# A change to a kernel

A Trainium2 kernel in raw Bass. Each change is traced through the code before it is run; then its result is given, and at the end why.

## The inputs

From the reference program:

~~~python
kernel_name = 'mk_vit_tower_d1_tok_img512_r4_5cf681'
~~~

The reference program's inputs, by name, type and shape:

~~~text
x: float32 [64, 3, 224, 224]
L0_tok_conv_w: float32 [768, 128]
L0_tok_conv_b: float32 [128]
L0_tok_cls_token: float32 [1, 1, 128]
L0_tok_pos_embed: float32 [1, 197, 128]
L0_tok_ln1_w: float32 [4, 128]
L0_tok_ln1_b: float32 [4, 128]
L0_tok_qkv_w: float32 [4, 128, 384]
L0_tok_qkv_b: float32 [4, 384]
L0_tok_proj_w: float32 [4, 128, 128]
L0_tok_proj_b: float32 [4, 128]
L0_tok_ln2_w: float32 [4, 128]
L0_tok_ln2_b: float32 [4, 128]
L0_tok_fc1_w: float32 [4, 128, 256]
L0_tok_fc1_b: float32 [4, 256]
L0_tok_fc2_w: float32 [4, 256, 128]
L0_tok_fc2_b: float32 [4, 128]
L0_tok_norm_w: float32 [128]
L0_tok_norm_b: float32 [128]
L0_attn_Wq: float32 [128, 128]
L0_attn_Wk: float32 [128, 128]
L0_attn_Wv: float32 [128, 128]
L0_attn_Wo: float32 [128, 128]
L0_attn_decay_logit: float32 []
L0_attn_out_scale: float32 []
L0_ffn_attn_norm_w: float32 [128]
L0_ffn_wq: float32 [128, 128]
L0_ffn_wk: float32 [128, 128]
L0_ffn_wv: float32 [128, 128]
L0_ffn_wo: float32 [128, 128]
L0_ffn_ffn_norm_w: float32 [128]
L0_ffn_router_w: float32 [128, 8]
L0_ffn_w1: float32 [8, 128, 512]
L0_ffn_w2: float32 [8, 512, 128]
~~~

## The kernel

This version passes the check below. Parts that the changes do not touch are left out, as marked.

~~~python
from contextlib import ExitStack
import numpy as np
import concourse.bass as bass
from concourse import mybir
F32 = mybir.dt.float32
F32R = mybir.dt.float32r
I32 = mybir.dt.int32
U32 = mybir.dt.uint32
ACT = mybir.ActivationFunctionType
ALU = mybir.AluOpType
AX = mybir.AxisListType.X
P = 128
D = 128
B = 64
IMG = 224
PATCH = 16
GRID = IMG // PATCH
NTOK = GRID * GRID + 1
NPAD = NTOK + 1
BOTH = 2 * NPAD
TILES = ((0, P), (P, NTOK - P))
LAYERS = 4
HEADS = 8
NPAIR = HEADS // 2
HD = D // HEADS
STRIP = 2 * HD
# ... lines 27 to 31 left out
EPS = 1e-5
SCALE = HD ** -0.5
GROUPS = (0, 1)
SLOTS = (0, 1, 2, 3)
ROUNDS = B // len(SLOTS)
HALF = PATCH // 2
# ... lines 38 to 43 stand in the diff
L_WV = L_WK + D
L_WP = L_WV + D
L_W1 = L_WP + D
L_W2 = L_W1 + HID
L_BV = L_W2 + HC * D
L_BP = L_BV + D
L_B2 = L_BP + D
L_LN1 = L_B2 + D
L_LN2 = L_LN1 + 2
L_BQ = L_LN2 + 2
# ... lines 54 to 71 left out
C_COS = C_POS + NTOK
C_SIN = C_COS + NPAD
C_FW1 = C_SIN + NPAD
C_FW2 = C_FW1 + 1
C_CONVB = C_FW2 + 1
C_CLS = C_CONVB + 1
C_DECAY = C_CLS + 1
C_SCALE = C_DECAY + 1
C_N = C_SCALE + 1
NORMS = 2 * LAYERS + 5
TURNS = 2 * LAYERS + 3
ATTNS = LAYERS + 1
# ... lines 84 to 101 stand in the diff
    out = [rest[int(k)].pop(0) for k in ORDER[order]]
    assert rest == [[], []]
    return out
def steps(names, layer, group):
    return [(name, layer, group) for name in names]
def make_schedule():
    out = steps(("embed", "embed_turn"), 0, 0) + steps(("embed", "embed_turn"), 0, 1) + steps(FRONT, 0, 0)
    for l in range(LAYERS):
        out += weave("layer", steps(BACK, l, 0), steps(FRONT, l, 1))
        if l + 1 < LAYERS:
            out += weave("layer", steps(BACK, l, 1), steps(FRONT, l + 1, 0))
    out += weave("retention", steps(RETENTION, 0, 0), steps(BACK, LAYERS - 1, 1))
    out += weave("rope", steps(ROPE_FRONT, ROPE, 0), steps(RETENTION, 0, 1))
    out += weave("last", steps(ROPE_BACK, ROPE, 0), steps(ROPE_FRONT, ROPE, 1))
    return out + steps(ROPE_BACK, ROPE, 1)
SCHEDULE = make_schedule()
def slots_of(group):
    return (2 * group, 2 * group + 1)
def nth(start, n, s):
    return start + (2 * n + s % 2 + 1)
def build(nc, x, tower_w, const_w, sel_w, w1, w2, out):
    with ExitStack() as ctx:
        def sb(name, shape, dt=F32):
            return ctx.enter_context(nc.sbuf_tensor(name, shape, dt))
        def per_slot(name, shape, dt=F32):
            return [sb(f"{name}{s}", shape, dt) for s in SLOTS]
        def sem(name):
            return ctx.enter_context(nc.semaphore(name))
        def per_group(name):
            return [sem(f"{name}_g{g}") for g in GROUPS]
        tw = sb("tw", [P, LAYERS, L_N])
        cw = sb("cw", [P, C_N])
        up_w = sb("up_w", [P, FF])
        down_w = sb("down_w", [P, FC, D])
# ... lines 136 to 142 stand in the diff
        expert_i = sb("expert_i", [P, EXPERTS], I32)
        expert_f = sb("expert_f", [P, EXPERTS])
        mhalf = sb("mhalf", [P, 2])
        eps2 = sb("eps2", [P, 2])
        carrier = sb("carrier", [P, 20])
        lnd = sb("lnd", [P, 6])
        prob = per_slot("prob", [P, 2 * NPAIR * BOTH])
        h = per_slot("h", [P, 2, D])
        hh = per_slot("hh", [P, 2, D])
        yn = per_slot("yn", [P, 2, D])
        yT = per_slot("yT", [P, NPAD])
        oT = per_slot("oT", [P, NTOK])
        work = per_slot("work", [P, 2, BOTH])
        qk_hi = per_slot("qk_hi", [P, 2, NPAD], F32R)
        qk_lo = per_slot("qk_lo", [P, 2, NPAD], F32R)
# ... lines 158 to 165 stand in the diff
        rstd = per_slot("rstd", [P, 2])
        logit = per_slot("logit", [P, 2, EXPERTS])
        top = per_slot("top", [P, 2, EXPERTS])
        topi = per_slot("topi", [P, 2, EXPERTS], U32)
        topf = per_slot("topf", [P, 2, 2])
        gap = per_slot("gap", [P, 2])
        second = per_slot("second", [P, 2])
        den = per_slot("den", [P, 2])
        gate = per_slot("gate", [P, 2, 2])
        gates = per_slot("gates", [P, 2, EXPERTS])
        gates2 = per_slot("gates2", [P, 2, EXPERTS])
        def img(s):
            return prob[s][:, 0:GRID * IMG].rearrange("p (g w) -> p g w", w=IMG)
        def prob_of(s, t):
            n = NPAIR * BOTH
            return prob[s][:, t * n:(t + 1) * n].rearrange("p (u b) -> p u b", b=BOTH)
        psum = ctx.enter_context(nc.psum_tensor("psum", [P, 8, 512], F32))
        def bank(s, j):
            return psum[:, 2 * s + j, :]
        def pair_in(s, j):
            return bank(s, j)[:, 0:BOTH]
# ... lines 187 to 209 left out
        hi_ready = per_group("hi_ready")
        lo_ready = per_group("lo_ready")
        v_padded = per_group("v_padded")
        stacked = per_group("stacked")
        q_masked = per_group("q_masked")
        k_stacked = per_group("k_stacked")
# ... lines 216 to 222 stand in the diff
        summed = per_group("summed")
        attended = per_group("attended")
        den_ready = per_group("den_ready")
        oT_ready = per_group("oT_ready")
        proj_ready = per_group("proj_ready")
        bias_added = per_group("bias_added")
# ... lines 229 to 256 left out
        def _(sp):
            def load_images(rnd, g):
                for s in slots_of(g):
                    for c in range(3):
                        src = x[bass.ds(rnd * len(SLOTS) + s, 1), c, :, :].rearrange(
                            "o (g py) w -> py (o g) w", py=PATCH)
                        lo, hi = c * PATCH, (c + 1) * PATCH
                        sp.dma_start(img(s)[lo:hi, :, :], src).then_inc(img_loaded[g], 16)
# ... lines 265 to 271 left out
            sp.dma_start(prob[3][:, 0:4 * NPAIR * P], sel_w[:, :]).then_inc(const_loaded, 16)
            sp.dma_start(cw[:, :], const_w[:, :]).then_inc(const_loaded, 16)
# ... lines 274 to 306 left out
        def _(pe):
            mm = nc.tensor.matmul
# ... lines 309 to 311 left out
            with pe.Fori(0, ROUNDS) as i:
# ... lines 313 to 315 left out
                attns = pe.snap(i * (2 * ATTNS))
                halves = pe.snap(i * (2 * ATTNS * 2))
                eighths = pe.snap(i * (2 * ATTNS * 8))
# ... lines 319 to 325 left out
                def embed(l, g):
# ... lines 327 to 333 left out
                def embed_turn(l, g):
# ... lines 335 to 340 left out
                def turn(g, n):
                    for s in slots_of(g):
                        pe.wait_ge(normed[g], nth(norms, n, s))
                        for t, (t0, m) in enumerate(TILES):
                            last = nc.tensor.transpose(bank(s, 1)[:, t0:t0 + m], yn[s][0:m, t, :], ident[0:m, 0:m])
                        last.then_inc(turned[g], 1)
                def proj(l, g):
                    for s in slots_of(g):
                        pe.wait_ge(yT_ready[g], nth(turns, 2 * l, s))
                        mm(bank(s, 0)[:, 0:NPAD], weights(l, L_WQ), yT[s][:, :], start=True, stop=True)
                        mm(bank(s, 0)[:, NPAD:BOTH], weights(l, L_WK), yT[s][:, :], start=True,
                           stop=True).then_inc(qk_ready[g], 1)
                        to_tokens(s, 1, yT[s], weights(l, L_WV)).then_inc(v_ready[g], 1)
                def stack(l, g, half):
                    for s in slots_of(g):
                        if half == 0:
                            pe.wait_ge(lo_ready[g], nth(attns, l, s))
                        for j in range(2):
                            if half == 0 and j == 1:
                                pe.wait_ge(v_padded[g], nth(attns, l, s))
                            if half == 1:
                                read = (q_masked, k_stacked)[j]
                                pe.wait_ge(read[g], nth(halves, 2 * l, s))
                            for c in range(2):
                                dst = bank(s, j)[:, c * NPAD:(c + 1) * NPAD]
                                mm(dst, sel[:, 2 * j, 2 * half + c, :], qk_hi[s][:, j, :], start=True, stop=False)
# ... lines 367 to 398 stand in the diff
                        t, u = divmod(n, NPAIR)
# ... lines 400 to 413 stand in the diff
                            for u in range(NPAIR):
                                last = mm(bank(s, j)[STRIP * u:STRIP * (u + 1), 0:NTOK], values(t, m, par, u),
                                          prob_of(s, t)[0:m, u, par * NPAD:par * NPAD + NTOK],
                                          start=(t == par == 0), stop=(t == par == 1))
                    return last
                def sums(l, g):
                    for s in slots_of(g):
                        pe.wait_ge(prob_ready[g], nth(eighths, 8 * l + 7, s))
                        if l == ROPE:
                            pe.wait_ge(causal_done[g], nth(once * 2, 1, s))
                        weighted(s, 1, lambda t, m, par, u: den_ones[0:m, par, :]).then_inc(summed[g], 1)
                def attend(l, g):
                    for s in slots_of(g):
                        weighted(s, 0, lambda t, m, par, u: vpad[s][0:m, t, u, 48 * par:48 * par + STRIP]
                                 ).then_inc(attended[g], 1)
                def out_proj(l, g):
                    w = weights(l, L_WP) if l < LAYERS else cw[:, C_FWO:C_FWO + D]
                    for s in slots_of(g):
                        pe.wait_ge(oT_ready[g], nth(attns, l, s))
                        to_tokens(s, 0, oT[s], w).then_inc(proj_ready[g], 1)
                def up(l, g):
# ... lines 435 to 440 left out
                def down(l, g):
# ... lines 442 to 449 left out
                def ret_proj(l, g):
                    for s in slots_of(g):
                        pe.wait_ge(yT_ready[g], nth(turns, T_RET, s))
# ... lines 453 to 455 left out
                        to_tokens(s, 1, yT[s], cw[:, C_RV:C_RV + D]).then_inc(ret_qkv[g], 1)
                def ret_scores(l, g):
# ... lines 458 to 464 left out
                def ret_read(l, g):
# ... lines 466 to 471 left out
                def ret_out(l, g):
                    for s in slots_of(g):
                        pe.wait_ge(ret_turned[g], nth(once, 0, s))
                        to_tokens(s, 0, oT[s], cw[:, C_RO:C_RO + D]).then_inc(ret_ready[g], 1)
                def rope_proj(l, g):
                    for s in slots_of(g):
                        pe.wait_ge(yT_ready[g], nth(turns, T_RMS1, s))
                        for j, cols in enumerate(((C_FWQ, C_FWQS), (C_FWK, C_FWKS))):
                            for k, col in enumerate(cols):
                                last = mm(bank(s, j)[:, k * NPAD:(k + 1) * NPAD], cw[:, col:col + D], yT[s][:, :],
                                          start=True, stop=True)
                        last.then_inc(qk_ready[g], 1)
                def rope_v(l, g):
                    for s in slots_of(g):
                        pe.wait_ge(cos_done[g], nth(once, 0, s))
                        to_tokens(s, 1, yT[s], cw[:, C_FWV:C_FWV + D]).then_inc(v_ready[g], 1)
                def logits(l, g):
                    for s in slots_of(g):
                        pe.wait_ge(yT_ready[g], nth(turns, T_RMS2, s))
                        for t, (t0, m) in enumerate(TILES):
                            last = mm(bank(s, 1)[0:m, t * EXPERTS:(t + 1) * EXPERTS], yT[s][:, t0:t0 + m],
# ... lines 493 to 509 stand in the diff
                        part[name](l, g)
                with pe.Fori(0, EXPERTS) as e:
                    expert = pe.snap((i * EXPERTS + e) * 2)
                    added = pe.snap((i * (EXPERTS + 1) + e) * 2)
                    load_n = pe.snap((i * EXPERTS + e) * 16 + 16)
                    pe.wait_ge(up_loaded, load_n)
                    for s in SLOTS:
                        pe.wait_ge(ex_added[s // 2], nth(added, 0, s))
                        for c in range(FC):
                            last = mm(bank(s, c // 2)[:, c % 2 * NPAD:c % 2 * NPAD + NTOK],
                                      up_w[:, c * P:(c + 1) * P], yT[s][:, 0:NTOK], start=True, stop=True)
                        last.then_inc(ex_up[s // 2], 1)
                    pe.wait_ge(down_loaded, load_n)
                    for s in SLOTS:
                        pe.wait_ge(ex_gelu[s // 2], nth(expert, 0, s))
                        for t, (t0, m) in enumerate(TILES):
                            for c in range(FC):
                                last = mm(bank(s, 0)[0:m, t * D:(t + 1) * D],
                                          work[s][:, c // 2, c % 2 * NPAD + t0:c % 2 * NPAD + t0 + m],
# ... lines 529 to 531 left out
        def _(act):
# ... lines 533 to 539 left out
            with act.Fori(0, ROUNDS) as i:
                once = act.snap(i * 2)
                turns = act.snap(i * (2 * TURNS))
                attns = act.snap(i * (2 * ATTNS))
                halves = act.snap(i * (2 * ATTNS * 2))
                eighths = act.snap(i * (2 * ATTNS * 8))
                layers = act.snap(i * (2 * LAYERS))
                def to_yT(g, n, scale=None, bias=None):
                    kw = {k: v for k, v in (("scale", scale), ("bias", bias)) if v is not None}
                    for s in slots_of(g):
                        act.wait_ge(turned[g], nth(turns, n, s))
                        run(yT[s][:, 0:NTOK], bank(s, 1)[:, 0:NTOK], ACT.Identity if kw else ACT.Copy,
                            **kw).then_inc(yT_ready[g], 1)
                def column(l, c):
                    return tw[:, l, c:c + 1]
                def hi(l, g):
                    for s in slots_of(g):
                        act.wait_ge(qk_ready[g], nth(attns, l, s))
# ... lines 558 to 561 left out
                def rope_hi(l, g):
# ... lines 563 to 566 left out
                def mask_q(l, g, half):
                    for s in slots_of(g):
                        act.wait_ge(stacked[g], nth(halves, 2 * l + half, s))
                        for par in range(2):
                            rows = slice(64 * par, 64 * par + 64)
                            last = run(q_mask[s][rows, 2 * half:2 * half + 2, par, :],
                                       pair_in(s, 0)[rows, :].rearrange("p (c n) -> p c n", c=2), ACT.Copy)
                        last.then_inc(q_masked[g], 1)
                def exps(l, g, k):
                    for n in (2 * k, 2 * k + 1):
                        t, u = divmod(n, NPAIR)
                        m = TILES[t][1]
                        for s in slots_of(g):
                            act.wait_ge(scores_ready[g], nth(eighths, 8 * l + n, s))
                            run(prob_of(s, t)[0:m, u, :], pair_in(s, u % 2)[0:m, :], ACT.Exp,
                                scale=SCALE).then_inc(prob_ready[g], 1)
                def gelu(l, g):
                    for s in slots_of(g):
                        act.wait_ge(up_ready[g], nth(layers, l, s))
                        for c in range(HC):
                            cols = slice(c * NPAD, c * NPAD + NTOK)
                            last = run(work[s][:, 0, cols], bank(s, 0)[:, cols], ACT.Gelu, bias=column(l, L_B1 + c))
                        last.then_inc(gelu_ready[g], 1)
                def ret_keep_qk(l, g):
                    for s in slots_of(g):
                        act.wait_ge(ret_qkv[g], nth(once, 0, s))
                        run(work[s][:, 0, :].rearrange("p (j n) -> p j n", j=2)[:, :, 0:NTOK],
                            pair_in(s, 0).rearrange("p (j n) -> p j n", j=2)[:, :, 0:NTOK],
                            ACT.Copy).then_inc(ret_qk[g], 1)
                def ret_turn(l, g):
                    for s in slots_of(g):
                        act.wait_ge(ret_sum[g], nth(once, 0, s))
                        run(oT[s][:, :], bank(s, 1)[:, 0:NTOK], ACT.Copy).then_inc(ret_turned[g], 1)
                def second_gate(l, g):
                    for s in slots_of(g):
# ... lines 602 to 615 stand in the diff
                        part[name](l, g)
                with act.Fori(0, EXPERTS) as e:
                    expert = act.snap((i * EXPERTS + e) * 2)
                    for s in SLOTS:
                        act.wait_ge(ex_up[s // 2], nth(expert, 0, s))
                        run(work[s][:, :, :].rearrange("p a (c n) -> p a c n", c=2)[:, :, :, 0:NTOK],
                            psum[:, 2 * s:2 * s + 2, 0:BOTH].rearrange("p a (c n) -> p a c n", c=2)[:, :, :, 0:NTOK],
                            ACT.Gelu).then_inc(ex_gelu[s // 2], 1)
        @block.gpsimd
        def _(pool):
            for s in SLOTS:
                first = 4 * NPAIR * P if s == SLOTS[-1] else 0
                last = nc.gpsimd.memset(prob[s][:, first:], 0.0)
            last.then_inc(pool_set, 1)
            for s in SLOTS:
                for a in (hh, yn, yT, stats, mv, ve, gap, gates, gates2, logit, den, second, vpad, topf, gate, top,
                          rstd, work):
                    nc.gpsimd.memset(a[s][:], 0.0)
                nc.gpsimd.memset(h[s][:, :, :], 0.0).then_inc(h_free[s // 2], 32)
# ... lines 635 to 640 stand in the diff
            for par in range(2):
                nc.gpsimd.memset(den_ones[:, par, par * HD:(par + 1) * HD], 1.0)
            for t, (t0, _) in enumerate(TILES):
                nc.gpsimd.iota(work[1][:, 0, t * NPAD:(t + 1) * NPAD].bitcast(I32), pattern=[[-1, NPAD]], base=t0 - 1,
                               channel_multiplier=1)
# ... lines 646 to 655 stand in the diff
            pool.wait_ge(act_set, 3)
            for t, (t0, _) in enumerate(TILES):
                last = nc.gpsimd.affine_select(out=decay_t[:, t, :], in_=decay_t[:, t, :], pattern=[[-1, NPAD]],
                                               compare_op=ALU.is_gt, fill=0.0, base=t0, channel_multiplier=1)
            last.then_inc(pool_set, 1)
            with pool.Fori(0, ROUNDS) as i:
                once = pool.snap(i * 2)
                norms = pool.snap(i * (2 * NORMS))
                eighths = pool.snap(i * (2 * ATTNS * 8))
                def invert(g, n, rms=False):
                    for s in slots_of(g):
                        pool.wait_ge(moments[g], nth(norms, n, s))
                        nc.gpsimd.tensor_tensor(ve[s][:, :], ve[s][:, :] if rms else mv[s][:, :, 1], eps2[:, :],
                                                ALU.add).then_inc(eps_added[g], 1)
# ... lines 670 to 680 left out
                def cut(l, g, t):
                    if l != ROPE:
                        return
                    t0, m = TILES[t]
                    for s in slots_of(g):
                        pool.wait_ge(prob_ready[g], nth(eighths, 8 * l + 4 * t + NPAIR - 1, s))
# ... lines 687 to 689 left out
                        nc.gpsimd.affine_select(out=p, in_=p, pattern=[[0, HEADS], [1, NPAD]],
                                                compare_op=ALU.is_ge, fill=0.0, base=-t0,
                                                channel_multiplier=-1).then_inc(causal_done[g], 1)
                def sum_up(l, g):
                    for s in slots_of(g):
                        pool.wait_ge(normed[g], nth(norms, N_RMS2, s))
                        for t, (_, m) in enumerate(TILES):
                            last = nc.gpsimd.tensor_tensor(h[s][0:m, t, :], h[s][0:m, t, :], hh[s][0:m, t, :],
                                                           ALU.add)
                        last.then_inc(sum_ready[g], 1)
                part = {
                    "stat": lambda l, g: invert(g, 2 * l), "stat2": lambda l, g: invert(g, 2 * l + 1),
                    "norm": lambda l, g: add_row(l, g, 2 * l, L_BP, bias_added),
                    "norm2": lambda l, g: add_row(l, g, 2 * l + 1, L_B2, mlp_bias),
                    "final_stat": lambda l, g: invert(g, N_FINAL), "ret_stat": lambda l, g: invert(g, N_RET),
                    "x_stat": lambda l, g: invert(g, N_X), "rms1_stat": lambda l, g: invert(g, N_RMS1, True),
                    "rms2_stat": lambda l, g: invert(g, N_RMS2, True),
                    "scores1": lambda l, g: cut(l, g, 0), "scores3": lambda l, g: cut(l, g, 1),
                    "rms2_norm": sum_up,
                }
                for name, l, g in SCHEDULE:
                    if name in part:
                        part[name](l, g)
        @block.vector
        def _(dve):
            v = nc.vector
            cleared = (neg_max, q_mask)
# ... lines 717 to 724 stand in the diff
                    v.memset(a[s][:].bitcast(U32), 0)
            dve.wait_ge(const_loaded, 48)
            v.tensor_copy(sel[:, :, :, :].rearrange("p a u n -> p (a u n)"),
                          prob[3][:, 0:4 * NPAIR * P]).then_inc(dve_set, 1)
            v.tensor_scalar(cw[:, C_POS + 1:C_POS + NTOK], cw[:, C_POS + 1:C_POS + NTOK], cw[:, C_CONVB:C_CONVB + 1],
                            None, ALU.add)
            v.tensor_scalar(cw[:, C_POS:C_POS + 1], cw[:, C_POS:C_POS + 1], cw[:, C_CLS:C_CLS + 1], None, ALU.add)
            v.tensor_scalar(lnd[:, 0:1], cw[:, C_DECAY:C_DECAY + 1], -1.0, None, ALU.mult).then_inc(dve_set, 1)
            dve.wait_ge(dve_set, 2)
            v.tensor_scalar(lnd[:, 4:5], lnd[:, 0:1], 0.0, None, ALU.max)
            v.tensor_tensor(lnd[:, 1:2], lnd[:, 0:1], cw[:, C_DECAY:C_DECAY + 1], ALU.min).then_inc(dve_set, 1)
# ... lines 736 to 738 left out
            v.tensor_scalar(decay_t[:, :, :].rearrange("p t n -> p (t n)"), work[1][:, 0, :].bitcast(I32), 0.0, None,
                            ALU.max).then_inc(dve_set, 1)
            dve.wait_ge(pool_set, 4)
            with dve.Fori(0, ROUNDS) as i:
# ... lines 743 to 745 left out
                attns = dve.snap(i * (2 * ATTNS))
                halves = dve.snap(i * (2 * ATTNS * 2))
                eighths = dve.snap(i * (2 * ATTNS * 8))
# ... lines 749 to 751 left out
                def embed(l, g):
                    for s in slots_of(g):
                        dve.wait_ge(patches[g], nth(once, 0, s))
                        v.tensor_copy(oT[s][:, 0:1], cw[:, C_POS:C_POS + 1])
                        v.tensor_tensor(oT[s][:, 1:NTOK], bank(s, 0)[:, 0:NTOK - 1], cw[:, C_POS + 1:C_POS + NTOK],
                                        ALU.add).then_inc(embedded[g], 1)
                def embed_turn(l, g):
# ... lines 759 to 764 left out
                def moments_of(g, src, n, ready, nth_ready, rms=False):
# ... lines 766 to 776 left out
                    if rms:
                        for s in slots_of(g):
                            dve.wait_ge(mean_ready[g], nth(twice, (N_RMS1, N_RMS2).index(n), s))
                            for t, (_, m) in enumerate(TILES):
                                last = v.scalar_tensor_tensor(ve[s][0:m, t:t + 1], mv[s][0:m, t, 0:1],
                                                              mv[s][0:m, t, 0:1], mv[s][0:m, t, 1:2], ALU.mult,
                                                              ALU.add)
                            last.then_inc(moments[g], 1)
                def apply(g, src, dst, n, rms=False):
                    for s in slots_of(g):
                        dve.wait_ge(rstd_ready[g], nth(norms, n, s))
                        for t, (_, m) in enumerate(TILES):
                            if rms:
                                last = v.tensor_scalar(dst[s][0:m, t, :], src[s][0:m, t, :], rstd[s][0:m, t:t + 1],
                                                       None, ALU.mult)
                            else:
                                last = v.tensor_scalar(dst[s][0:m, t, :], src[s][0:m, t, :], mv[s][0:m, t, 0:1],
                                                       rstd[s][0:m, t:t + 1], ALU.subtract, ALU.mult)
                        last.then_inc(normed[g], 1)
                def stat(l, g):
                    if l == 0:
                        moments_of(g, h, 0, h_start, (once, 0))
                    else:
                        moments_of(g, h, 2 * l, mlp_added, (layers, l - 1))
# ... lines 801 to 807 stand in the diff
                        for j, c in enumerate((L_BQ, L_BK)):
                            last = v.scalar_tensor_tensor(qk_lo[s][:, j, :], bank(s, 0)[:, j * NPAD:(j + 1) * NPAD],
                                                          tw[:, l, c:c + 1], qk_hi[s][:, j, :].bitcast(F32), ALU.add,
                                                          ALU.subtract)
                        last.then_inc(lo_ready[g], 1)
                        dve.wait_ge(v_ready[g], nth(attns, l, s))
                        for t, (_, m) in enumerate(TILES):
                            dst, src = heads_apart(s, t, m)
                            last = v.tensor_tensor(dst, src, bias[0:m], ALU.add)
                        last.then_inc(v_padded[g], 1)
                def rope_rotate(l, g):
                    for s in slots_of(g):
                        dve.wait_ge(qk_ready[g], nth(attns, ROPE, s))
                        for j in range(2):
                            cols = slice(j * NPAD, (j + 1) * NPAD)
                            v.tensor_tensor(work[s][:, 0, cols], bank(s, j)[:, 0:NPAD], cw[:, C_COS:C_COS + NPAD],
                                            ALU.mult)
                            last = v.tensor_tensor(work[s][:, 1, cols], bank(s, j)[:, NPAD:BOTH],
                                                   cw[:, C_SIN:C_SIN + NPAD], ALU.mult)
                        last.then_inc(cos_done[g], 1)
                    for s in slots_of(g):
                        dve.wait_ge(cos_done[g], nth(once, 0, s))
                        v.tensor_tensor(work[s][:, 0, :], work[s][:, 0, :], work[s][:, 1, :],
                                        ALU.add).then_inc(rotated[g], 1)
                def rope_values(l, g):
                    for s in slots_of(g):
                        dve.wait_ge(hi_ready[g], nth(attns, ROPE, s))
                        v.tensor_tensor(qk_lo[s][:, :, :], work[s][:, 0, :].rearrange("p (j n) -> p j n", j=2),
                                        qk_hi[s][:, :, :].bitcast(F32), ALU.subtract).then_inc(lo_ready[g], 1)
                        dve.wait_ge(v_ready[g], nth(attns, ROPE, s))
                        for t, (_, m) in enumerate(TILES):
                            last = v.tensor_copy(*heads_apart(s, t, m))
                        last.then_inc(v_padded[g], 1)
# ... lines 841 to 862 stand in the diff
                        v.reciprocal(yT[s][:, 0:NTOK], bank(s, 1)[:, 0:NTOK]).then_inc(den_ready[g], 1)
                def normalise(l, g):
                    for s in slots_of(g):
                        dve.wait_ge(den_ready[g], nth(attns, l, s))
                        dve.wait_ge(attended[g], nth(attns, l, s))
                        v.tensor_tensor(oT[s][:, :], bank(s, 0)[:, 0:NTOK], yT[s][:, 0:NTOK],
                                        ALU.mult).then_inc(oT_ready[g], 1)
                def add_tokens(s, dst, j):
                    for t, (_, m) in enumerate(TILES):
                        last = v.tensor_tensor(dst[s][0:m, t, :], bank(s, j)[0:m, t * D:(t + 1) * D],
                                               dst[s][0:m, t, :], ALU.add)
                    return last
                def add_attention(l, g):
                    for s in slots_of(g):
                        if l < LAYERS:
                            dve.wait_ge(bias_added[g], nth(layers, l, s))
                        dve.wait_ge(proj_ready[g], nth(attns, l, s))
                        add_tokens(s, h if l < LAYERS else hh, 0).then_inc(attn_added[g], 1)
                def add_mlp(l, g):
# ... lines 882 to 885 left out
                def final_scale(l, g):
# ... lines 887 to 919 left out
                def route(l, g):
# ... lines 921 to 954 left out
                    for s in slots_of(g):
                        linked(6, s)
                        for dst, k in ((gates2, 1), (gates, 0)):
                            for t in range(2):
                                last = v.tensor_scalar(dst[s][:, t, :], expert_f[:, :], topf[s][:, t, k:k + 1],
                                                       gate[s][:, t, k:k + 1], ALU.is_equal, ALU.mult)
                        link(7, s, last)
                    for s in slots_of(g):
                        linked(7, s)
                        link(8, s, v.tensor_tensor(gates[s][:, :, :], gates[s][:, :, :], gates2[s][:, :, :], ALU.add))
                    for s in slots_of(g):
                        linked(8, s)
                        dve.wait_ge(sum_ready[g], nth(once, 0, s))
# ... lines 968 to 980 stand in the diff
                    "ret_norm": lambda l, g: apply(g, h, yn, N_RET), "ret_proj": ret_keep_v, "ret_scores": ret_weigh,
                    "ret_out": ret_add, "x_stat": lambda l, g: moments_of(g, h, N_X, ret_added, (once, 0)),
                    "x_norm": lambda l, g: apply(g, h, hh, N_X),
                    "rms1_stat": lambda l, g: moments_of(g, hh, N_RMS1, normed, (norms, N_X), rms=True),
                    "rms1_norm": lambda l, g: apply(g, hh, yn, N_RMS1, rms=True), "rope_proj": rope_rotate,
                    "rope_turn": rope_values,
                    "rms2_stat": lambda l, g: moments_of(g, hh, N_RMS2, attn_added, (attns, ROPE), rms=True),
                    "rms2_norm": lambda l, g: apply(g, hh, yn, N_RMS2, rms=True), "route": route,
# ... lines 989 to 992 left out
                with dve.Fori(0, EXPERTS) as e:
                    expert = dve.snap((i * EXPERTS + e) * 2)
                    added = dve.snap((i * (EXPERTS + 1) + e) * 2)
                    for s in SLOTS:
                        dve.wait_ge(ex_added[s // 2], nth(added, 0, s))
                        dve.wait_ge(ex_down[s // 2], nth(expert, 0, s))
                        for t, (_, m) in enumerate(TILES):
# ... lines 1000 to 1023 left out
def kernel(**inputs):
# ... lines 1025 to 1027 left out
    def rows(v):
        return np.broadcast_to(np.asarray(v).reshape(1, -1), (P, np.asarray(v).size))
# ... lines 1030 to 1057 left out
~~~

## The check

Each version is built for the chip and then run in the instruction-level simulator with its race detector on. The run must end, and the outputs must be finite and agree with the reference within bounds. A version can fail by a data race, a semaphore race, a deadlock, NaN or inf, wrong values, a read of memory that it has not written, or a refusal by the build. The simulator fills memory that was never written with NaN and refuses most reads of bytes that still belong to an earlier tile. The race detector takes semaphore waits and drains, with what follows from them, as order. Queue order serves between TensorE's matmuls and transposes, except in the row-tile case below; on another engine it does not order a compute instruction's write after an earlier compute instruction's read, whatever the distance. It also counts as data races, when nothing orders them, two engines on one PSUM bank and 32-partition quadrant, reads included; two matmuls from different row tiles of one tiling mode into one bank and quadrant; and two Pool instructions in which different Q7 cores both read or both write the same 16 partitions, the cores being counted from each operand's start partition. A wait on an engine's compute instruction covers its earlier compute instructions. Most reads of SBUF or PSUM bytes last written under another tensor's name are refused, padding included.

## Change 1, to the kernel above

~~~diff
--- before.py
+++ after.py
@@ -38,6 +38,7 @@
 XROWS = 3 * PATCH
 XSHIFT = 64
 MASKED = -1.0e30
+MAXROW = 3 * HD
 VSTEP = 80
 L_WQ = 0
 L_WK = L_WQ + D
@@ -84,18 +85,21 @@
 ROPE = LAYERS
 N_FINAL, N_RET, N_X, N_RMS1, N_RMS2 = range(2 * LAYERS, NORMS)
 T_RET, T_RMS1, T_RMS2 = range(2 * LAYERS, TURNS)
-FRONT = ("stat", "norm", "proj", "stack0", "stack1", "rows0", "rows1", "rows2", "rows3", "place")
-BACK = ("scores0", "scores1", "scores2", "scores3", "sums", "attend", "out", "stat2", "norm2", "up", "down")
-RETENTION = ("final_stat", "final_norm", "final_scale", "ret_stat", "ret_norm", "ret_proj", "ret_scores",
+FRONT = ("stat", "norm", "turn", "proj", "split", "stack0", "stack1", "rows0", "rows1", "rows2", "rows3", "rows4",
+         "rows5", "rows6", "rows7", "place")
+BACK = ("scores0", "scores1", "scores2", "scores3", "sums", "invert", "attend", "normalise", "out", "add", "stat2",
+        "norm2", "turn2", "up", "down", "add2")
+RETENTION = ("final_stat", "final_norm", "final_scale", "ret_stat", "ret_norm", "ret_turn", "ret_proj", "ret_scores",
              "ret_read", "ret_out")
-ROPE_FRONT = ("x_stat", "x_norm", "rms1_stat", "rms1_norm", "rope_proj", "rope_turn", "stack0", "stack1",
-              "rows0", "rows1", "rows2", "rows3", "place")
-ROPE_BACK = ("scores0", "scores1", "scores2", "scores3", "sums", "attend", "out", "rms2_stat", "rms2_norm", "route")
+ROPE_FRONT = ("x_stat", "x_norm", "rms1_stat", "rms1_norm", "rms1_turn", "rope_proj", "rope_turn", "stack0",
+              "stack1", "rows0", "rows1", "rows2", "rows3", "rows4", "rows5", "rows6", "rows7", "place")
+ROPE_BACK = ("scores0", "scores1", "scores2", "scores3", "sums", "invert", "attend", "normalise", "out", "add",
+             "rms2_stat", "rms2_norm", "rms2_turn", "route")
 ORDER = {
-    "layer": "010101010101010101010",
-    "retention": "10101010101101010101",
-    "rope": "0101001010010101001010",
-    "last": "10101011010101011010101",
+    "layer": "01011011010010011001101100110100",
+    "retention": "10101010110011110101101011",
+    "rope": "0101000101001101001000010010",
+    "last": "10101011101001001001111011001101",
 }
 def weave(order, a, b):
     rest = [list(a), list(b)]
@@ -136,7 +140,8 @@
         ident = sb("ident", [P, P])
         ident_r = sb("ident_r", [P, P], F32R)
         sel = sb("sel", [P, 4, NPAIR, P], F32R)
-        sel_row = sb("sel_row", [P, NPAIR, P], F32R)
+        own_parts = sb("own_parts", [P, 2, NPAIR])
+        own_max = sb("own_max", [P, NPAIR])
         causal_r = sb("causal_r", [P, 2, NPAD], F32R)
         den_ones = sb("den_ones", [P, 2, STRIP])
         decay_t = sb("decay_t", [P, 2, NPAD])
@@ -158,8 +163,7 @@
         k_st = per_slot("k_st", [P, NPAIR, NPAD], F32R)
         q_mask = per_slot("q_mask", [P, NPAIR, 2, NPAD], F32R)
         vpad = per_slot("vpad", [P, 2, NPAIR, VSTEP])
-        neg_max = per_slot("neg_max", [P, 12 + P], F32R)
-        maxT = per_slot("maxT", [P, BOTH], F32R)
+        neg_max = per_slot("neg_max", [P, 2, P], F32R)
         stats = per_slot("stats", [P, 2, 6])
         mv = per_slot("mv", [P, 2, 2])
         ve = per_slot("ve", [P, 2])
@@ -216,7 +220,7 @@
         rows_ready = per_group("rows_ready")
         max_ready = per_group("max_ready")
         max_placed = per_group("max_placed")
-        maxT_ready = per_group("maxT_ready")
+        max_in_q = per_group("max_in_q")
         scores_ready = per_group("scores_ready")
         prob_ready = per_group("prob_ready")
         causal_done = per_group("causal_done")
@@ -367,32 +371,29 @@
                                 last = mm(dst, sel[:, 2 * j + 1, 2 * half + c, :], qk_lo[s][:, j, :], start=False,
                                           stop=True)
                         last.then_inc(stacked[g], 1)
-                def rows(l, g, k):
-                    for n in (2 * k, 2 * k + 1):
-                        t, u = divmod(n, NPAIR)
-                        t0, m = TILES[t]
-                        for s in slots_of(g):
-                            if n == 0:
-                                pe.wait_ge(q_masked[g], nth(halves, 2 * l + 1, s))
-                                pe.wait_ge(k_stacked[g], nth(halves, 2 * l + 1, s))
-                            if n >= 2:
-                                pe.wait_ge(max_ready[g], nth(eighths, 8 * l + n - 2, s))
-                            for par in range(2):
-                                dst = bank(s, u % 2)[0:m, par * NPAD:(par + 1) * NPAD]
-                                if l == ROPE:
-                                    mm(dst, ident_r[:, 0:m], causal_r[:, t, :], start=True, stop=False)
-                                last = mm(dst, q_mask[s][:, u, par, t0:t0 + m], k_st[s][:, u, :],
-                                          start=(l != ROPE), stop=True)
-                            last.then_inc(rows_ready[g], 1)
+                def rows(l, g, n):
+                    t, u = divmod(n, NPAIR)
+                    t0, m = TILES[t]
+                    for s in slots_of(g):
+                        if n == 0:
+                            pe.wait_ge(q_masked[g], nth(halves, 2 * l + 1, s))
+                            pe.wait_ge(k_stacked[g], nth(halves, 2 * l + 1, s))
+                        if n >= 2:
+                            pe.wait_ge(max_ready[g], nth(eighths, 8 * l + n - 2, s))
+                        for par in range(2):
+                            dst = bank(s, u % 2)[0:m, par * NPAD:(par + 1) * NPAD]
+                            if l == ROPE:
+                                mm(dst, ident_r[:, 0:m], causal_r[:, t, :], start=True, stop=False)
+                            last = mm(dst, q_mask[s][:, u, par, t0:t0 + m], k_st[s][:, u, :],
+                                      start=(l != ROPE), stop=True)
+                        last.then_inc(rows_ready[g], 1)
                 def place(l, g):
                     for s in slots_of(g):
                         pe.wait_ge(max_ready[g], nth(eighths, 8 * l + 7, s))
-                        for par in range(2):
-                            for t, (t0, m) in enumerate(TILES):
-                                c = 4 * (2 * t + par)
-                                n = m + m % 2
-                                last = mm(bank(s, 0)[:, par * NPAD + t0:par * NPAD + t0 + n],
-                                          neg_max[s][0:m, c:c + P], ident_r[0:m, 0:n], start=True, stop=True)
+                        for t, (t0, m) in enumerate(TILES):
+                            n = m + m % 2
+                            last = mm(bank(s, 0)[:, t0:t0 + n], neg_max[s][0:m, t, :], ident_r[0:m, 0:n], start=True,
+                                      stop=True)
                         last.then_inc(max_placed[g], 1)
                 def scores(l, g, k):
                     for n in (2 * k, 2 * k + 1):
@@ -400,14 +401,12 @@
                         t0, m = TILES[t]
                         for s in slots_of(g):
                             if n < 2:
-                                pe.wait_ge(maxT_ready[g], nth(attns, l, s))
+                                pe.wait_ge(max_in_q[g], nth(attns, l, s))
                             else:
                                 pe.wait_ge(prob_ready[g], nth(eighths, 8 * l + n - 2, s))
                             dst = pair_in(s, u % 2)[0:m, :]
                             mm(dst, k_st[s][:, u, t0:t0 + m], q_mask[s][:, u, :, :].rearrange("p a n -> p (a n)"),
-                               start=True, stop=False)
-                            mm(dst, sel_row[:, u, 0:m], maxT[s][:, :], start=False,
-                               stop=True).then_inc(scores_ready[g], 1)
+                               start=True, stop=True).then_inc(scores_ready[g], 1)
                 def weighted(s, j, values):
                     for t, (t0, m) in enumerate(TILES):
                         for par in range(2):
@@ -493,17 +492,16 @@
                                       cw[:, C_ROUT:C_ROUT + EXPERTS], start=True, stop=True)
                         last.then_inc(logits_ready[g], 1)
                 part = {
-                    "embed": embed, "embed_turn": embed_turn, "norm": lambda l, g: turn(g, 2 * l), "proj": proj,
+                    "embed": embed, "embed_turn": embed_turn, "turn": lambda l, g: turn(g, 2 * l), "proj": proj,
                     "stack0": lambda l, g: stack(l, g, 0), "stack1": lambda l, g: stack(l, g, 1),
-                    "rows0": lambda l, g: rows(l, g, 0), "rows1": lambda l, g: rows(l, g, 1),
-                    "rows2": lambda l, g: rows(l, g, 2), "rows3": lambda l, g: rows(l, g, 3), "place": place,
+                    **{f"rows{n}": lambda l, g, n=n: rows(l, g, n) for n in range(8)}, "place": place,
                     "scores0": lambda l, g: scores(l, g, 0), "scores1": lambda l, g: scores(l, g, 1),
                     "scores2": lambda l, g: scores(l, g, 2), "scores3": lambda l, g: scores(l, g, 3),
-                    "sums": sums, "attend": attend, "out": out_proj, "norm2": lambda l, g: turn(g, 2 * l + 1), "up": up,
-                    "down": down, "ret_norm": lambda l, g: turn(g, N_RET), "ret_proj": ret_proj,
+                    "sums": sums, "attend": attend, "out": out_proj, "turn2": lambda l, g: turn(g, 2 * l + 1), "up": up,
+                    "down": down, "ret_turn": lambda l, g: turn(g, N_RET), "ret_proj": ret_proj,
                     "ret_scores": ret_scores, "ret_read": ret_read, "ret_out": ret_out,
-                    "rms1_norm": lambda l, g: turn(g, N_RMS1), "rope_proj": rope_proj, "rope_turn": rope_v,
-                    "rms2_norm": lambda l, g: turn(g, N_RMS2), "route": logits,
+                    "rms1_turn": lambda l, g: turn(g, N_RMS1), "rope_proj": rope_proj, "rope_turn": rope_v,
+                    "rms2_turn": lambda l, g: turn(g, N_RMS2), "route": logits,
                 }
                 for name, l, g in SCHEDULE:
                     if name in part:
@@ -602,14 +600,14 @@
                         act.wait_ge(gap_ready[g], nth(once, 0, s))
                         run(second[s][:, :], gap[s][:, :], ACT.Exp).then_inc(second_ready[g], 1)
                 part = {
-                    "norm": lambda l, g: to_yT(g, 2 * l, column(l, L_LN1), column(l, L_LN1 + 1)), "proj": hi,
+                    "turn": lambda l, g: to_yT(g, 2 * l, column(l, L_LN1), column(l, L_LN1 + 1)), "proj": hi,
                     "stack0": lambda l, g: mask_q(l, g, 0), "stack1": lambda l, g: mask_q(l, g, 1),
                     "scores0": lambda l, g: exps(l, g, 0), "scores1": lambda l, g: exps(l, g, 1),
                     "scores2": lambda l, g: exps(l, g, 2), "scores3": lambda l, g: exps(l, g, 3),
-                    "norm2": lambda l, g: to_yT(g, 2 * l + 1, column(l, L_LN2), column(l, L_LN2 + 1)), "up": gelu,
-                    "ret_norm": lambda l, g: to_yT(g, T_RET), "ret_proj": ret_keep_qk, "ret_read": ret_turn,
-                    "rms1_norm": lambda l, g: to_yT(g, T_RMS1, cw[:, C_FW1:C_FW1 + 1]), "rope_turn": rope_hi,
-                    "rms2_norm": lambda l, g: to_yT(g, T_RMS2, cw[:, C_FW2:C_FW2 + 1]), "route": second_gate,
+                    "turn2": lambda l, g: to_yT(g, 2 * l + 1, column(l, L_LN2), column(l, L_LN2 + 1)), "up": gelu,
+                    "ret_turn": lambda l, g: to_yT(g, T_RET), "ret_proj": ret_keep_qk, "ret_read": ret_turn,
+                    "rms1_turn": lambda l, g: to_yT(g, T_RMS1, cw[:, C_FW1:C_FW1 + 1]), "rope_turn": rope_hi,
+                    "rms2_turn": lambda l, g: to_yT(g, T_RMS2, cw[:, C_FW2:C_FW2 + 1]), "route": second_gate,
                 }
                 for name, l, g in SCHEDULE:
                     if name in part:
@@ -635,6 +633,7 @@
             nc.gpsimd.memset(mhalf[:, :], -0.5)
             nc.gpsimd.memset(eps2[:, :], EPS)
             nc.gpsimd.memset(den_ones[:, :, :], 0.0)
+            nc.gpsimd.memset(own_parts[:, :, :], 0.0)
             nc.gpsimd.iota(expert_i[:, :], pattern=[[1, EXPERTS]], base=0, channel_multiplier=0)
             nc.gpsimd.memset(ident[:, :], 0.0).then_inc(pool_set, 1)
             pool.wait_ge(pool_set, 2)
@@ -646,10 +645,8 @@
                 m = work[0][:, 0, t * NPAD:(t + 1) * NPAD]
                 nc.gpsimd.affine_select(out=m, in_=m, pattern=[[-1, NPAD]], compare_op=ALU.is_ge, fill=MASKED,
                                         base=t0, channel_multiplier=1)
-            for u in range(NPAIR):
-                m = work[2][:, 0, 0:P] if u == 0 else yn[u][:, 0, :]
-                nc.gpsimd.affine_select(out=m, in_=m, pattern=[[0, P]], compare_op=ALU.not_equal, fill=1.0,
-                                        base=-u, channel_multiplier=1)
+            nc.gpsimd.affine_select(out=own_parts[:, :, :], in_=own_parts[:, :, :], pattern=[[-64, 2], [-1, NPAIR]],
+                                    compare_op=ALU.not_equal, fill=1.0, base=-MAXROW, channel_multiplier=1)
             nc.gpsimd.affine_select(out=ident[:, :], in_=ident[:, :], pattern=[[-1, P]],
                                     compare_op=ALU.not_equal, fill=1.0, base=0,
                                     channel_multiplier=1).then_inc(pool_set, 1)
@@ -717,8 +714,7 @@
             dve.wait_ge(pool_set, 3)
             v.tensor_copy(ident_r[:, :], ident[:, :])
             v.tensor_copy(causal_r[:, :, :], work[0][:, 0, :].rearrange("p (t n) -> p t n", t=2))
-            for u in range(NPAIR):
-                v.tensor_copy(sel_row[:, u, :], work[2][:, 0, 0:P] if u == 0 else yn[u][:, 0, :])
+            v.tensor_tensor(own_max[:, :], own_parts[:, 0, :], own_parts[:, 1, :], ALU.add)
             v.tensor_copy(expert_f[:, :], expert_i[:, :])
             for s in SLOTS:
                 for a in cleared:
@@ -801,7 +797,7 @@
                 def heads_apart(s, t, m):
                     return (vpad[s][0:m, t, :, :].rearrange("p u (k d) -> p u k d", d=HD)[:, :, 0::4, :],
                             bank(s, 1)[0:m, t * D:(t + 1) * D].rearrange("p (u a d) -> p u a d", a=2, d=HD))
-                def proj(l, g):
+                def split(l, g):
                     bias = tw[:, l, L_BV:L_BV + D].rearrange("p (u a d) -> p u a d", a=2, d=HD)
                     for s in slots_of(g):
                         dve.wait_ge(hi_ready[g], nth(attns, l, s))
@@ -841,22 +837,28 @@
                 def keep_k(l, g, half):
                     for s in slots_of(g):
                         dve.wait_ge(stacked[g], nth(halves, 2 * l + half, s))
-                        v.tensor_copy(k_st[s][:, 2 * half:2 * half + 2, :],
-                                      pair_in(s, 1).rearrange("p (c n) -> p c n", c=2)).then_inc(k_stacked[g], 1)
-                def maxima(l, g, k):
-                    for n in (2 * k, 2 * k + 1):
-                        t, u = divmod(n, NPAIR)
-                        m = TILES[t][1]
-                        c = 8 * t + u
-                        for s in slots_of(g):
-                            dve.wait_ge(rows_ready[g], nth(eighths, 8 * l + n, s))
-                            v.tensor_reduce(neg_max[s][0:m, c:c + 5:4],
-                                            pair_in(s, u % 2)[0:m, :].rearrange("p (a n) -> p a n", a=2)[:, :, 0:NTOK],
-                                            AX, ALU.max, negate=True).then_inc(max_ready[g], 1)
-                def keep_max(l, g):
+                        ones = own_max[:, 2 * half:2 * half + 2].unsqueeze(2).broadcast_to([P, 2, NPAD])
+                        v.tensor_tensor(k_st[s][:, 2 * half:2 * half + 2, :],
+                                        pair_in(s, 1).rearrange("p (c n) -> p c n", c=2), ones,
+                                        ALU.add).then_inc(k_stacked[g], 1)
+                def maxima(l, g, n):
+                    t, u = divmod(n, NPAIR)
+                    m = TILES[t][1]
+                    c = MAXROW + u
+                    for s in slots_of(g):
+                        dve.wait_ge(rows_ready[g], nth(eighths, 8 * l + n, s))
+                        v.tensor_reduce(neg_max[s][0:m, t, c:c + 65:64],
+                                        pair_in(s, u % 2)[0:m, :].rearrange("p (a n) -> p a n", a=2)[:, :, 0:NTOK],
+                                        AX, ALU.max, negate=True).then_inc(max_ready[g], 1)
+                def put_max(l, g):
                     for s in slots_of(g):
                         dve.wait_ge(max_placed[g], nth(attns, l, s))
-                        v.tensor_copy(maxT[s][:, :], pair_in(s, 0)).then_inc(maxT_ready[g], 1)
+                        for par in range(2):
+                            rows = slice(64 * par + 32, 64 * par + 64)
+                            q = q_mask[s][rows, :, par, :]
+                            placed = bank(s, 0)[rows, 0:NPAD].unsqueeze(1).broadcast_to([32, NPAIR, NPAD])
+                            last = v.tensor_tensor(q, placed, q.bitcast(F32), ALU.add)
+                        last.then_inc(max_in_q[g], 1)
                 def invert_sums(l, g):
                     for s in slots_of(g):
                         dve.wait_ge(summed[g], nth(attns, l, s))
@@ -968,13 +970,12 @@
                         v.memset(carrier[:, 16 + s:17 + s], 0.0).then_inc(ex_added[g], 1)
                 part = {
                     "embed": embed, "embed_turn": embed_turn, "stat": stat,
-                    "norm": lambda l, g: apply(g, h, yn, 2 * l), "proj": proj,
+                    "norm": lambda l, g: apply(g, h, yn, 2 * l), "split": split,
                     "stack0": lambda l, g: keep_k(l, g, 0), "stack1": lambda l, g: keep_k(l, g, 1),
-                    "rows0": lambda l, g: maxima(l, g, 0), "rows1": lambda l, g: maxima(l, g, 1),
-                    "rows2": lambda l, g: maxima(l, g, 2), "rows3": lambda l, g: maxima(l, g, 3),
-                    "place": keep_max, "sums": invert_sums, "attend": normalise, "out": add_attention,
+                    **{f"rows{n}": lambda l, g, n=n: maxima(l, g, n) for n in range(8)}, "place": put_max,
+                    "invert": invert_sums, "normalise": normalise, "add": add_attention,
                     "stat2": lambda l, g: moments_of(g, h, 2 * l + 1, attn_added, (attns, l)),
-                    "norm2": lambda l, g: apply(g, h, yn, 2 * l + 1), "down": add_mlp,
+                    "norm2": lambda l, g: apply(g, h, yn, 2 * l + 1), "add2": add_mlp,
                     "final_stat": lambda l, g: moments_of(g, h, N_FINAL, mlp_added, (layers, LAYERS - 1)),
                     "final_norm": lambda l, g: apply(g, h, yn, N_FINAL), "final_scale": final_scale,
                     "ret_stat": lambda l, g: moments_of(g, h, N_RET, scaled_tok, (twice, 1)),
~~~

### Trace

1. Hunks in order.
- Constants: adds `MAXROW` = 3*16 = 48.
- Step lists: turns and DVE drains get their own steps, `rows0..7` replace four, and four new `ORDER` strings come in.
- Buffers: `sel_row` and `maxT` go. `own_parts` [P,2,4] and `own_max` [P,4] arrive. `neg_max` becomes [P,2,128].
- Semaphore `maxT_ready` becomes `max_in_q`.
- PE: `rows` takes one n, `place` writes 198 columns of bank 0, and `scores` is one matmul. Dict keys are renamed.
- ACT: keys only.
- Pool: `own_parts` memset and one affine_select replace the row selectors in `work[2]` and `yn`.
- DVE: builds `own_max`; `proj` becomes `split`; `keep_k` adds ones; `maxima` writes other columns; `put_max` adds into `q_mask`; keys change.

2. Do the strings fit the `assert rest == [[], []]`? FRONT has 16 steps and BACK 16; "layer" has 32 characters with zeros 3+5+3+5 = 16. RETENTION has 10 and BACK 16; "retention" has 26 characters with zeros 4+4+2 = 10. ROPE_FRONT has 9+8+1 = 18 steps; "rope" has 28 characters with ones 4+4+2 = 10. ROPE_BACK has 14; "last" has 32 characters with ones 5+3+5+5 = 18. All lists empty exactly.

3. Could an engine wait on a producer placed later in SCHEDULE? `split` waits `hi_ready` (ACT, step `proj`) and `v_ready` (PE, `proj`), both earlier. `stack0` waits `lo_ready` and `v_padded`, from `split`. `turn` waits `normed`, from `norm`. `attend` has no wait on invert. `normalise` waits `den_ready` from `invert` and `attended` from `attend`. `out` waits `oT_ready`, and `add` waits `proj_ready` and `bias_added` (Pool, `norm`). `up` follows `turn2`; `add2` follows `down`. The next `stat` needs `mlp_added`, and its FRONT comes in a later weave. In the rope lists, `rms1_turn` precedes `rope_proj`, and `rms2_turn` precedes `route`. Every wait points to the same or an earlier step, and within `rowsN` the direction is PE then DVE. No cycle appears; groups use separate slots and semaphores.

4. Does any renamed step lose its worker? PE: `turn`, `turn2`, `ret_turn`, `rms1_turn`, `rms2_turn` are present. ACT has the same five. DVE has `split`, `invert`, `normalise`, `add`, `add2`, and `place` is `put_max`. The lambdas bind `n=n` and receive `(l, g)`. Pool keys `norm`, `norm2`, `scores1`, `scores3`, `rms2_norm` still exist in the lists.

5. Semaphore values. `max_ready` rises once per (n, s), in n-then-slot order. Layer 0: n=0 gives 1 and 2, n=7 gives 15 and 16; `place` waits nth(.., 7, s) = 15 or 16. Layer 3, n=2 waits index 24, values 49 and 50. `max_in_q` rises once per slot per attention: 1,2 for layer 0 and 9,10 for ROPE; five attentions match `attns` = i*10. `scores` for n=0,1 waits these numbers.

6. Is `own_max` right? The select value is p - 64a - u - 48, so `own_parts` is 1 at p = 48+64a+u. The sum of both halves is 1 at 48+u and 112+u. Pool's memset precedes the `ident` memset whose increment `pool.wait_ge(pool_set, 2)` needs. The select precedes the increment to 3 that DVE waits on. DVE's own later read needs completion, since the Trainium skill ("VectorE: DVE Perf Modes") says the DRAIN does not make a same-engine read-after-write safe. `dve.wait_ge(dve_set, 2)` comes after later DVE increments and covers the write of `own_max`.

7. `keep_k`: input 0 is bank(s,1) viewed [128,2,198], input 1 is SBUF [128,2] broadcast to the same, output F32R. One PSUM input and one SBUF input is legal on VectorE. Half 0 takes columns 0,1 of `own_max`, half 1 takes 2,3, matching the chunks written. `k_st` row 48+u becomes 1 only in chunk u, if the stacked row was zero.

8. Are rows 48 to 63 of each 64-row half zero? That rests on `sel_w`, whose construction is left out. The printed code shows hi and lo selectors for q and k in 64-row halves and a constant of 3*HD; nothing printed contradicts three 16-row blocks. This stays an open dependence, not a fault.

9. `maxima`: c = 48+u, slice c:c+65:64 names 48+u and 112+u, two columns for two parities; the largest is 115 < 128. The rest of `neg_max` stays zero from the `cleared` memset, which takes any shape through `a[s][:]`. Tile 1 uses rows 0..68 only, and `place` reads `[0:m]`, so no stale row enters. Rewriting in the next layer follows DVE's wait on `max_placed`, so PE's read is finished.

10. `place`: tile 0 writes columns 0..127, tile 1 has n = 70 and writes 128..197, a total of 198. Column 197 multiplies `ident_r[0:69, 69]`, zeros, so it is a written 0. The output row is the `neg_max` column, thus rows 48+u and 112+u hold -max. Bank 0 was last read by maxima n=6, covered by the n=7 wait.

11. `put_max`: par 0 rows 32..63, par 1 rows 96..127, legal starts. Inputs are PSUM [32,4,198] with a zero step in the middle and the same-position `q_mask` bytes; an element-for-element in-place add. Rows 32..47 gain 0, since those `neg_max` columns are zero. Does adding every u' max to every chunk mix heads? Row 48+u' in chunk u multiplies `k_st` row 48+u', which is 0 unless u'=u. The other parity's rows of `q_mask` remain zero. Each score gets exactly its own -max, as the removed `sel_row` matmul gave.

12. Do maxima leak into the next layer's rows? `mask_q` rewrites all 64 rows of its parity in both halves, and rows n=0 waits both halves of `q_masked`. The ones in `k_st` then meet zero q rows, so the maxima are unaffected.

13. Races on `q_mask`. DVE writes after `max_placed`, a PE increment later than all row matmuls, which had waited for ACT's writes. PE scores wait `max_in_q`. ACT's next `mask_q` waits `stacked`, later on PE than those scores, so it follows both DVE's write and PE's reads.

14. Banks. Scores n=0 writes bank 0 and n=1 bank 1, both after `max_in_q`; bank 1's last reader, maxima n=7, is covered. `sums` writes bank 1 after `prob_ready` 7, and `invert` reads it. `attend` writes bank 0 while DVE reads bank 1: different banks. `turn2` writes bank 1 after `normed`, a later DVE increment than invert.

15. Removed blocks: `work[2]` and `yn` keep their zero memsets, so no unwritten read arises. Space: `maxT` and `sel_row` free 8384 bytes, `neg_max` adds 1856; the total shrinks.

16. Weighing: no fault was found. The riskiest access is `put_max`'s in-place add into `q_mask`, closed by `dve.wait_ge(max_placed[g], ...)` and `pe.wait_ge(max_in_q[g], ...)`. What remains is the unseen zero rows of `sel_w` and the builder's broadcast helpers. A pass is expected.

Verdict before the run: it passes the check (chance of passing: 86 in 100).

### Result

The version passed the check.

## Why change 1 passed

A near version failed with a data race:

~~~text
RaceCondition: Serialization hazard (Pool instruction with Q7 core 4 reading SBUF partitions 64-79 then Pool instruction with Q7 core 0 reading SBUF partitions 64-79): the earlier instruction is Pool instruction #97 and engine Pool is only synchronized with Pool instructions through #91 when the current instruction issues; two Q7 cores both reading, or both writing, the same 16 SBUF partitions at the same time can corrupt data and hang the Pool engine (seen on trn2 hardware). Make the Pool engine wait for the earlier instruction's completion before it issues the current one.
Earlier instruction:
[cut]
~~~

From that version to this one:

~~~diff
--- before.py
+++ after.py
@@ -141,4 +141,5 @@
         ident_r = sb("ident_r", [P, P], F32R)
         sel = sb("sel", [P, 4, NPAIR, P], F32R)
+        own_parts = sb("own_parts", [P, 2, NPAIR])
         own_max = sb("own_max", [P, NPAIR])
         causal_r = sb("causal_r", [P, 2, NPAD], F32R)
@@ -633,5 +634,5 @@
             nc.gpsimd.memset(eps2[:, :], EPS)
             nc.gpsimd.memset(den_ones[:, :, :], 0.0)
-            nc.gpsimd.memset(own_max[:, :], 0.0)
+            nc.gpsimd.memset(own_parts[:, :, :], 0.0)
             nc.gpsimd.iota(expert_i[:, :], pattern=[[1, EXPERTS]], base=0, channel_multiplier=0)
             nc.gpsimd.memset(ident[:, :], 0.0).then_inc(pool_set, 1)
@@ -645,8 +646,6 @@
                 nc.gpsimd.affine_select(out=m, in_=m, pattern=[[-1, NPAD]], compare_op=ALU.is_ge, fill=MASKED,
                                         base=t0, channel_multiplier=1)
-            for par in range(2):
-                nc.gpsimd.affine_select(out=own_max[64 * par:64 * par + 64, :], in_=own_max[64 * par:64 * par + 64, :],
-                                        pattern=[[-1, NPAIR]], compare_op=ALU.not_equal, fill=1.0, base=-MAXROW,
-                                        channel_multiplier=1)
+            nc.gpsimd.affine_select(out=own_parts[:, :, :], in_=own_parts[:, :, :], pattern=[[-64, 2], [-1, NPAIR]],
+                                    compare_op=ALU.not_equal, fill=1.0, base=-MAXROW, channel_multiplier=1)
             nc.gpsimd.affine_select(out=ident[:, :], in_=ident[:, :], pattern=[[-1, P]],
                                     compare_op=ALU.not_equal, fill=1.0, base=0,
@@ -716,4 +715,5 @@
             v.tensor_copy(ident_r[:, :], ident[:, :])
             v.tensor_copy(causal_r[:, :, :], work[0][:, 0, :].rearrange("p (t n) -> p t n", t=2))
+            v.tensor_tensor(own_max[:, :], own_parts[:, 0, :], own_parts[:, 1, :], ALU.add)
             v.tensor_copy(expert_f[:, :], expert_i[:, :])
             for s in SLOTS:
~~~

The setup on Pool is where it could most easily have broken. The message states the deciding rule: two Q7 cores that both read, or both write, the same 16 partitions need a wait between them. The check adds that the cores are counted from each operand's start partition.

The near version selected on `own_max[64 * par:64 * par + 64, :]`. At par 1 the operand starts at 64, so core 0 reads partitions 64-79. A start-0 operand over 128 partitions gives those partitions to core 4. The message names exactly that order, core 4 and then core 0, with Pool synchronized only through #91 while the earlier instruction is #97. The earlier one is likely the causal `affine_select` on `work[0][:, 0, ...]` just before the loop, since par 0 covers only partitions 0-63.

This version uses one select from partition 0, `out=own_parts[:, :, :]`. `pattern=[[-64, 2], [-1, NPAIR]]` moves the 64-row split into the free dimension: p - 64a - u - 48 is zero at p = 48+u and 112+u. Each core keeps its own partitions in that select and its printed neighbours. DVE folds the halves with `own_parts[:, 0, :], own_parts[:, 1, :], ALU.add`, after `dve.wait_ge(pool_set, 3)`.

The trace in hindsight. The forecast was right. The pass was reached through steps 2 to 15, of which the scheduling, `max_placed`/`max_in_q` and bank arguments hold. Step 6 proved the values of `own_parts` and its order to DVE, but never asked which Q7 core serves each partition; that was the risk the near version's run exposed. Step 16 named `put_max` as riskiest instead. Step 8 rested on the left-out layout of `sel_w`. The result settles that doubt, and the builder's broadcast helpers named in step 16, for the simulator only; the chip is not run.

To carry over. When a change adds a Pool compute instruction, compare the start partition of its operands with those of neighbouring Pool instructions that no wait separates; different starts over shared partitions put two Q7 cores on the same 16 partitions.
